# Pacing of the embedding-row gathers on the GpSimd queue in the raw-Bass DLRM tower kernel

A Trainium2 kernel in raw Bass, reviewed for correctness before it was run.

## The reference

~~~python
import numpy as np
import jax
import jax.numpy as jnp
def _softmax(x, axis=-1):
    return jax.nn.softmax(x, axis=axis)
def _gelu(x):
    return jax.nn.gelu(x, approximate=True)
def _silu(x):
    return jax.nn.silu(x)
def _sigmoid(x):
    return jax.nn.sigmoid(x)
def _layernorm(x, axis=-1, eps=1e-05):
    m = jnp.mean(x, axis=axis, keepdims=True)
    v = jnp.var(x, axis=axis, keepdims=True)
    return (x - m) / jnp.sqrt(v + eps)
def _scatter_add(tgt, idx, src, axis=0):
    return tgt.at[idx].add(src)
def _segment_sum(src, seg, n):
    return jax.ops.segment_sum(src, seg, n)
kernel_name = 'mk_dlrm_tower_d1_rec_r8_1a3c7e'
def setup_inputs(seed: int=0):
    np.random.seed(seed)
    _w = jnp.asarray
    def _rec_inputs():
        import jax
        import jax.numpy as jnp
        _tk = jax.random.key(seed)
        dense_ctx = jax.random.normal(jax.random.fold_in(_tk, 190), (1024, 16), jnp.float32)
        ids = jnp.stack([jax.random.randint(jax.random.fold_in(_tk, 200 + f), (1024,), 0, v, jnp.int32) for f, v in enumerate([12500, 1000, 1250, 12500, 1250, 1250, 125000, 1250, 1250, 1250, 1250, 1250, 1250, 125000, 12500, 1250, 125000, 1250, 1250, 1000, 12500, 12500, 12500, 1000, 1250, 1250, 12500, 1000, 1000, 1000, 1250, 1250])], axis=1)
        tbl_0 = 0.05 * jax.random.normal(jax.random.fold_in(_tk, 500 + 0), (12500, 64), jnp.float32)
        tbl_1 = 0.05 * jax.random.normal(jax.random.fold_in(_tk, 500 + 1), (1000, 64), jnp.float32)
        tbl_2 = 0.05 * jax.random.normal(jax.random.fold_in(_tk, 500 + 2), (1250, 64), jnp.float32)
        tbl_3 = 0.05 * jax.random.normal(jax.random.fold_in(_tk, 500 + 3), (12500, 64), jnp.float32)
        tbl_4 = 0.05 * jax.random.normal(jax.random.fold_in(_tk, 500 + 4), (1250, 64), jnp.float32)
        tbl_5 = 0.05 * jax.random.normal(jax.random.fold_in(_tk, 500 + 5), (1250, 64), jnp.float32)
        tbl_6 = 0.05 * jax.random.normal(jax.random.fold_in(_tk, 500 + 6), (125000, 64), jnp.float32)
        tbl_7 = 0.05 * jax.random.normal(jax.random.fold_in(_tk, 500 + 7), (1250, 64), jnp.float32)
        tbl_8 = 0.05 * jax.random.normal(jax.random.fold_in(_tk, 500 + 8), (1250, 64), jnp.float32)
        tbl_9 = 0.05 * jax.random.normal(jax.random.fold_in(_tk, 500 + 9), (1250, 64), jnp.float32)
        tbl_10 = 0.05 * jax.random.normal(jax.random.fold_in(_tk, 500 + 10), (1250, 64), jnp.float32)
        tbl_11 = 0.05 * jax.random.normal(jax.random.fold_in(_tk, 500 + 11), (1250, 64), jnp.float32)
        tbl_12 = 0.05 * jax.random.normal(jax.random.fold_in(_tk, 500 + 12), (1250, 64), jnp.float32)
        tbl_13 = 0.05 * jax.random.normal(jax.random.fold_in(_tk, 500 + 13), (125000, 64), jnp.float32)
        tbl_14 = 0.05 * jax.random.normal(jax.random.fold_in(_tk, 500 + 14), (12500, 64), jnp.float32)
        tbl_15 = 0.05 * jax.random.normal(jax.random.fold_in(_tk, 500 + 15), (1250, 64), jnp.float32)
        tbl_16 = 0.05 * jax.random.normal(jax.random.fold_in(_tk, 500 + 16), (125000, 64), jnp.float32)
        tbl_17 = 0.05 * jax.random.normal(jax.random.fold_in(_tk, 500 + 17), (1250, 64), jnp.float32)
        tbl_18 = 0.05 * jax.random.normal(jax.random.fold_in(_tk, 500 + 18), (1250, 64), jnp.float32)
        tbl_19 = 0.05 * jax.random.normal(jax.random.fold_in(_tk, 500 + 19), (1000, 64), jnp.float32)
        tbl_20 = 0.05 * jax.random.normal(jax.random.fold_in(_tk, 500 + 20), (12500, 64), jnp.float32)
        tbl_21 = 0.05 * jax.random.normal(jax.random.fold_in(_tk, 500 + 21), (12500, 64), jnp.float32)
        tbl_22 = 0.05 * jax.random.normal(jax.random.fold_in(_tk, 500 + 22), (12500, 64), jnp.float32)
        tbl_23 = 0.05 * jax.random.normal(jax.random.fold_in(_tk, 500 + 23), (1000, 64), jnp.float32)
        tbl_24 = 0.05 * jax.random.normal(jax.random.fold_in(_tk, 500 + 24), (1250, 64), jnp.float32)
        tbl_25 = 0.05 * jax.random.normal(jax.random.fold_in(_tk, 500 + 25), (1250, 64), jnp.float32)
        tbl_26 = 0.05 * jax.random.normal(jax.random.fold_in(_tk, 500 + 26), (12500, 64), jnp.float32)
        tbl_27 = 0.05 * jax.random.normal(jax.random.fold_in(_tk, 500 + 27), (1000, 64), jnp.float32)
        tbl_28 = 0.05 * jax.random.normal(jax.random.fold_in(_tk, 500 + 28), (1000, 64), jnp.float32)
        tbl_29 = 0.05 * jax.random.normal(jax.random.fold_in(_tk, 500 + 29), (1000, 64), jnp.float32)
        tbl_30 = 0.05 * jax.random.normal(jax.random.fold_in(_tk, 500 + 30), (1250, 64), jnp.float32)
        tbl_31 = 0.05 * jax.random.normal(jax.random.fold_in(_tk, 500 + 31), (1250, 64), jnp.float32)
        _rk = jax.random.fold_in(_tk, 7)
        W_top1 = 0.0441942 * jax.random.normal(jax.random.fold_in(_tk, 801), (512, 512), jnp.float32)
        W_top2 = 0.0441942 * jax.random.normal(jax.random.fold_in(_tk, 802), (512, 256), jnp.float32)
        W_top3 = 0.0625 * jax.random.normal(jax.random.fold_in(_tk, 803), (256, 1), jnp.float32)
        b_top1 = jnp.zeros((512,), jnp.float32)
        b_top2 = jnp.zeros((256,), jnp.float32)
        return (dense_ctx, ids, tbl_0, tbl_1, tbl_2, tbl_3, tbl_4, tbl_5, tbl_6, tbl_7, tbl_8, tbl_9, tbl_10, tbl_11, tbl_12, tbl_13, tbl_14, tbl_15, tbl_16, tbl_17, tbl_18, tbl_19, tbl_20, tbl_21, tbl_22, tbl_23, tbl_24, tbl_25, tbl_26, tbl_27, tbl_28, tbl_29, tbl_30, tbl_31, W_top1, b_top1, W_top2, b_top2, W_top3)
    dense_ctx, ids, tbl_0, tbl_1, tbl_2, tbl_3, tbl_4, tbl_5, tbl_6, tbl_7, tbl_8, tbl_9, tbl_10, tbl_11, tbl_12, tbl_13, tbl_14, tbl_15, tbl_16, tbl_17, tbl_18, tbl_19, tbl_20, tbl_21, tbl_22, tbl_23, tbl_24, tbl_25, tbl_26, tbl_27, tbl_28, tbl_29, tbl_30, tbl_31, W_top1, b_top1, W_top2, b_top2, W_top3 = _rec_inputs()
    def _L0_rec_setup():
        import jax, jax.numpy as jnp
        import numpy as np
        FIELDS = 32
        EMBED = 64
        PAIRS = FIELDS * (FIELDS - 1) // 2
        BATCH = 256
        key = jax.random.key(seed)
        k1, k2 = jax.random.split(key)
        x = jax.random.normal(k1, (BATCH, FIELDS, EMBED), dtype=jnp.float32)
        kernel = jax.random.normal(k2, (EMBED, PAIRS, EMBED), dtype=jnp.float32) * 0.05
        return {'x': x, 'kernel': kernel}
    _L0_rec_all = _L0_rec_setup()
    _L0_rec_in = {k: v for k, v in _L0_rec_all.items() if k in ('kernel',)}
    del _L0_rec_all
    return {'dense_ctx': dense_ctx, 'ids': ids, 'tbl_0': tbl_0, 'tbl_1': tbl_1, 'tbl_2': tbl_2, 'tbl_3': tbl_3, 'tbl_4': tbl_4, 'tbl_5': tbl_5, 'tbl_6': tbl_6, 'tbl_7': tbl_7, 'tbl_8': tbl_8, 'tbl_9': tbl_9, 'tbl_10': tbl_10, 'tbl_11': tbl_11, 'tbl_12': tbl_12, 'tbl_13': tbl_13, 'tbl_14': tbl_14, 'tbl_15': tbl_15, 'tbl_16': tbl_16, 'tbl_17': tbl_17, 'tbl_18': tbl_18, 'tbl_19': tbl_19, 'tbl_20': tbl_20, 'tbl_21': tbl_21, 'tbl_22': tbl_22, 'tbl_23': tbl_23, 'tbl_24': tbl_24, 'tbl_25': tbl_25, 'tbl_26': tbl_26, 'tbl_27': tbl_27, 'tbl_28': tbl_28, 'tbl_29': tbl_29, 'tbl_30': tbl_30, 'tbl_31': tbl_31, 'W_top1': W_top1, 'b_top1': b_top1, 'W_top2': W_top2, 'b_top2': b_top2, 'W_top3': W_top3, 'L0_rec_kernel': _L0_rec_in['kernel']}
def reference(dense_ctx, ids, tbl_0, tbl_1, tbl_2, tbl_3, tbl_4, tbl_5, tbl_6, tbl_7, tbl_8, tbl_9, tbl_10, tbl_11, tbl_12, tbl_13, tbl_14, tbl_15, tbl_16, tbl_17, tbl_18, tbl_19, tbl_20, tbl_21, tbl_22, tbl_23, tbl_24, tbl_25, tbl_26, tbl_27, tbl_28, tbl_29, tbl_30, tbl_31, W_top1, b_top1, W_top2, b_top2, W_top3, L0_rec_kernel):
    import jax
    import jax.numpy as jnp
    def _L0_rec_ref(x, kernel):
        import jax, jax.numpy as jnp
        import numpy as np
        FIELDS = 32
        EMBED = 64
        PAIRS = FIELDS * (FIELDS - 1) // 2
        BATCH = 256
        iu, ju = jnp.triu_indices(FIELDS, k=1)
        p = x[:, iu, :]
        q = x[:, ju, :]
        result = jnp.einsum('bpe,fpe,bpf->bp', p, kernel, q)
        return result
    e = jnp.stack([tbl_0[ids[:, 0]], tbl_1[ids[:, 1]], tbl_2[ids[:, 2]], tbl_3[ids[:, 3]], tbl_4[ids[:, 4]], tbl_5[ids[:, 5]], tbl_6[ids[:, 6]], tbl_7[ids[:, 7]], tbl_8[ids[:, 8]], tbl_9[ids[:, 9]], tbl_10[ids[:, 10]], tbl_11[ids[:, 11]], tbl_12[ids[:, 12]], tbl_13[ids[:, 13]], tbl_14[ids[:, 14]], tbl_15[ids[:, 15]], tbl_16[ids[:, 16]], tbl_17[ids[:, 17]], tbl_18[ids[:, 18]], tbl_19[ids[:, 19]], tbl_20[ids[:, 20]], tbl_21[ids[:, 21]], tbl_22[ids[:, 22]], tbl_23[ids[:, 23]], tbl_24[ids[:, 24]], tbl_25[ids[:, 25]], tbl_26[ids[:, 26]], tbl_27[ids[:, 27]], tbl_28[ids[:, 28]], tbl_29[ids[:, 29]], tbl_30[ids[:, 30]], tbl_31[ids[:, 31]]], axis=1)
    z = _L0_rec_ref(e, L0_rec_kernel)
    z = z.reshape(z.shape[0], -1)
    h = jnp.concatenate([z, dense_ctx], axis=1)
    h = jnp.maximum(h @ W_top1 + b_top1, 0.0)
    h = jnp.maximum(h @ W_top2 + b_top2, 0.0)
    y = h @ W_top3
    return y
_drawn_inputs = setup_inputs
def setup_inputs(seed=0):
    import zlib
    import numpy as np
    out = dict(_drawn_inputs(seed))
    spreads = {'b_top1': (0.0, 0.1), 'b_top2': (0.0, 0.1)}
    factors = {'tbl_0': 6.197,
     'tbl_1': 6.113,
     'tbl_2': 5.718,
     'tbl_3': 5.913,
     'tbl_4': 4.778,
     'tbl_5': 6.412,
     'tbl_6': 5.676,
     'tbl_7': 4.985,
     'tbl_8': 5.711,
     'tbl_9': 5.567,
     'tbl_10': 5.607,
     'tbl_11': 5.314,
     'tbl_12': 5.136,
     'tbl_13': 5.064,
     'tbl_14': 5.751,
     'tbl_15': 5.475,
     'tbl_16': 5.1,
     'tbl_17': 5.818,
     'tbl_18': 5.001,
     'tbl_19': 5.562,
     'tbl_20': 5.455,
     'tbl_21': 5.715,
     'tbl_22': 6.205,
     'tbl_23': 5.841,
     'tbl_24': 5.831,
     'tbl_25': 5.346,
     'tbl_26': 5.593,
     'tbl_27': 5.615,
     'tbl_28': 5.826,
     'tbl_29': 5.536,
     'tbl_30': 5.4,
     'tbl_31': 6.05}
    for name, (base, spread) in spreads.items():
        noise = np.random.default_rng([zlib.crc32(name.encode()), seed]).standard_normal(out[name].shape)
        drawn = base * np.exp(spread * noise) if base else spread * noise
        out[name] = jnp.asarray(drawn.astype(out[name].dtype))
    for name, factor in factors.items():
        out[name] = (out[name] * factor).astype(out[name].dtype)
    return out
~~~

## The kernel before

This version passed the check below.

~~~python
import concourse.bass as bass
from concourse import mybir
from contextlib import ExitStack
BATCH, FIELDS, EMBED, DENSE = 1024, 32, 64, 16
H1, H2 = 512, 256
P = 128
PAIRS = FIELDS * (FIELDS - 1) // 2
HALVES = 2
HB = BATCH // HALVES
BT = HB // P
PACKS = FIELDS // 2
TILE_SUMS = P // 2
ZT = H1 // P
RAW = 8
XRING = 20
TRING = 3
PRING = 10
BURST = 4
KLOADS = ((1, 3), (4, 5), (6, 7), (8, 9), (10, 11), (12, 13), (14, 15))
UNITS = [(k, m) for k in range(1, PACKS) for m in range(k + k % 2)]
NU = len(UNITS)
UNIT_COLS = [EMBED if k == m else P for k, m in UNITS]
UNIT_COL = [sum(UNIT_COLS[:u]) for u in range(NU)]
KCOLS = sum(UNIT_COLS)
SUMS = [(u, n) for u, (k, m) in enumerate(UNITS) for n in range(1 if k == m else 2)]
NS = len(SUMS)
def z_slot(s):
    return s // TILE_SUMS, s % 4, s % TILE_SUMS // 4
BURSTS = [list(range(v, v + BURST)) for v in range(0, HALVES * NU, BURST)]
NB = len(BURSTS)
def packs_due(b):
    if b >= NB:
        return []
    top = [v // NU * PACKS + UNITS[v % NU][0] for v in (BURSTS[b][0] - 1, BURSTS[b][-1]) if v >= 0]
    return list(range(top[0] + 1 if len(top) > 1 else 0, top[-1] + 1))
def phases():
    out, at, flat = [], 0, [(h, s) for h in range(HALVES) for s in range(NS)]
    for b in range(NB + 2):
        ready = min(b, NB) * BURST
        phase = []
        while at < len(flat) and flat[at][0] * NU + SUMS[flat[at][1]][0] < ready:
            phase.append(flat[at])
            at += 1
            if flat[at - 1][1] % TILE_SUMS == TILE_SUMS - 1 or flat[at - 1][1] == NS - 1:
                break
        out.append(phase)
    return out
PHASES = phases()
while not PHASES[-1]:
    PHASES.pop()
PHASES_TO = {(h, s): sum(bool(q) for q in PHASES[:b + 1]) for b, phase in enumerate(PHASES) for h, s in phase}
UNIT_SUMMED = [PHASES_TO[v // NU, max(s for s, (u, _) in enumerate(SUMS) if u == v % NU)] for v in range(HALVES * NU)]
LAST_SUM = [min(NS, (t + 1) * TILE_SUMS) - 1 for t in range(ZT)]
PIECES = 4
MLP_AFTER = {NB // 2 + 2 + piece: piece for piece in range(PIECES)}
PIECE_BANKS = (2, 2, 2, 1)
PER_HALF = sum(PIECE_BANKS)
def piece_count(h, piece):
    return h * PER_HALF + sum(PIECE_BANKS[:piece + 1])
def turns():
    out = []
    for b, burst in enumerate(BURSTS):
        out += [("unit", v) for v in burst]
        if b in MLP_AFTER:
            out.append(("piece", (0, MLP_AFTER[b])))
    return out + [("piece", (1, piece)) for piece in range(PIECES)]
TURNS = turns()
TURN_OF = {who: a for a, who in enumerate(TURNS)}
def build(nc, ids, tables, kmat, dense, w1, b1, w2, b2, w3, sel, sel_dense, ident, y):
    fp32, i32 = mybir.dt.float32, mybir.dt.int32
    ALU, ACT = mybir.AluOpType, mybir.ActivationFunctionType
    ctx = ExitStack()
    with ctx:
        def sb(name, shape, dt=fp32):
            return ctx.enter_context(nc.sbuf_tensor(name, shape, dt))
        def sem(name):
            return ctx.enter_context(nc.semaphore(name))
        ids_sb = sb("ids_sb", [P, BATCH // P, FIELDS], i32)
        ident_sb = sb("ident_sb", [P, P])
        sel_sb = sb("sel_sb", [P, 62])
        sel_dense_sb = sb("sel_dense_sb", [P, 4, 32])
        w1_sb = sb("w1_sb", [P, ZT, H1])
        w2_sb = sb("w2_sb", [P, H1 // P, H2])
        w3_sb = sb("w3_sb", [P, H2 // P])
        b1_sb = sb("b1_sb", [P, H1 // P])
        b2_sb = sb("b2_sb", [P, H2 // P])
        dense_sb = sb("dense_sb", [P, BATCH])
        k_sb = sb("k_sb", [P, KCOLS])
        raw = sb("raw", [P, RAW, BT, 2, EMBED])
        xt = sb("xt", [P, XRING, HB])
        prod = sb("prod", [P, PRING, 2, HB])
        zt = sb("zt", [P, ZT, HB])
        h1 = sb("h1", [P, H1 // P, HB])
        h2 = sb("h2", [P, H2 // P, HB])
        y_sb = sb("y_sb", [1, BATCH])
        t_ps = ctx.enter_context(nc.psum_tensor("t_ps", [P, TRING, 2, HB], fp32))
        prep_ps = ctx.enter_context(nc.psum_tensor("prep_ps", [P, HB], fp32))
        z_ps = ctx.enter_context(nc.psum_tensor("z_ps", [P, HB], fp32))
        ids_in, ident_in, sel_in, weights_in = sem("ids_in"), sem("ident_in"), sem("sel_in"), sem("weights_in")
        k_in = [sem(f"k_in{n}") for n in range(len(KLOADS))]
        gathered = [sem(f"gathered{s}") for s in range(RAW)]
        transposed, x_copied = sem("transposed"), sem("x_copied")
        t_done, prod_done, summed, z_copied = sem("t_done"), sem("prod_done"), sem("summed"), sem("z_copied")
        layer_done, layer_copied, y_stored = sem("layer_done"), sem("layer_copied"), sem("y_stored")
        block = ctx.enter_context(nc.Block())
        def half_unit(v):
            h, u = divmod(v, NU)
            k, m = UNITS[u]
            return h, u, k, m
        @block.sync
        def _(sp):
            sp.dma_start(ids_sb[:], ids).then_inc(ids_in, 16)
            sp.dma_start(ident_sb[:], ident).then_inc(ident_in, 16)
            for n, (first, last) in enumerate(KLOADS):
                us = [u for u, (k, _) in enumerate(UNITS) if first <= k <= last]
                begin, end = UNIT_COL[us[0]], UNIT_COL[us[-1]] + UNIT_COLS[us[-1]]
                sp.dma_start(k_sb[:, begin:end], kmat[:, begin:end]).then_inc(k_in[n], 16)
        @block.gpsimd
        def _(pool):
            pool.wait_ge(ids_in, 16)
            for p in range(HALVES * PACKS):
                h, k = divmod(p, PACKS)
                if p >= RAW:
                    pool.wait_ge(transposed, p - RAW + 1)
                for f in range(2):
                    for t in range(BT):
                        nc.gpsimd.indirect_dma_start(
                            raw[:, p % RAW, t, f, :], None, tables[2 * k + f],
                            bass.IndirectOffsetOnAxis(ap=ids_sb[:, h * BT + t, 2 * k + f:2 * k + f + 1], axis=0),
                        ).then_inc(gathered[p % RAW], 16)
        @block.scalar
        def _(act):
            act.dma_start(sel_sb[:], sel).then_inc(sel_in, 16)
            act.dma_start(sel_dense_sb[:], sel_dense).then_inc(sel_in, 16)
            act.dma_start(dense_sb[:], dense).then_inc(sel_in, 16)
            for dst, src in ((w1_sb, w1), (w2_sb, w2), (w3_sb, w3), (b1_sb, b1), (b2_sb, b2)):
                act.dma_start(dst[:], src).then_inc(weights_in, 16)
            def copy_x(p):
                act.wait_ge(transposed, p + 1)
                if p >= XRING:
                    act.wait_ge(prod_done, NU)
                nc.scalar.activation(xt[:, p % XRING, :], prep_ps[:], ACT.Copy).then_inc(x_copied, 1)
            def copy_z(h, t):
                act.wait_ge(summed, PHASES_TO[h, LAST_SUM[t]])
                if h:
                    act.wait_ge(layer_done, piece_count(0, 1))
                nc.scalar.activation(zt[:, t, :], z_ps[:], ACT.Copy).then_inc(z_copied, 1)
            def copy_layer(h, piece):
                slot = TURN_OF["piece", (h, piece)] % TRING
                if h == 0 and piece == 0:
                    act.wait_ge(weights_in, 80)
                for n in range(PIECE_BANKS[piece]):
                    act.wait_ge(layer_done, piece_count(h, piece) - PIECE_BANKS[piece] + n + 1)
                    if piece < 2:
                        m = 2 * piece + n
                        nc.scalar.activation(h1[:, m, :], t_ps[:, slot, n, :], ACT.Relu,
                                             bias=b1_sb[:, m:m + 1]).then_inc(layer_copied, 1)
                    elif piece == 2:
                        nc.scalar.activation(h2[:, n, :], t_ps[:, slot, n, :], ACT.Relu,
                                             bias=b2_sb[:, n:n + 1]).then_inc(layer_copied, 1)
                    else:
                        nc.scalar.activation(y_sb[:, h * HB:(h + 1) * HB], t_ps[0:1, slot, 0, :],
                                             ACT.Copy).then_inc(layer_copied, 1)
                if piece == PIECES - 1:
                    act.wait_ge(layer_copied, piece_count(h, piece))
                    act.dma_start(y[:, h * HB:(h + 1) * HB], y_sb[:, h * HB:(h + 1) * HB]).then_inc(y_stored, 16)
            for p in packs_due(0):
                copy_x(p)
            for b in range(len(PHASES)):
                if b in MLP_AFTER:
                    copy_layer(0, MLP_AFTER[b])
                for p in packs_due(b + 1):
                    copy_x(p)
                for h, s in PHASES[b]:
                    if s in LAST_SUM:
                        copy_z(h, LAST_SUM.index(s))
            for piece in range(PIECES):
                copy_layer(1, piece)
            act.wait_ge(y_stored, 16 * HALVES)
        @block.vector
        def _(dve):
            def multiply(v):
                h, u, k, m = half_unit(v)
                slot, own = TURN_OF["unit", v] % TRING, v % PRING
                here = (h * PACKS + k) % XRING
                dve.wait_ge(x_copied, h * PACKS + k + 1)
                if v >= PRING:
                    dve.wait_ge(summed, UNIT_SUMMED[v - PRING])
                dve.wait_ge(t_done, v + 1)
                if m < k:
                    nc.vector.tensor_tensor(prod[:, own], t_ps[:, slot],
                                            xt[:, here:here + 1, :].broadcast_to([P, 2, HB]),
                                            ALU.mult).then_inc(prod_done, 1)
                else:
                    before = (h * PACKS + k - 1) % XRING
                    nc.vector.tensor_tensor(prod[EMBED:P, own, 0, :], t_ps[EMBED:P, slot, 0, :],
                                            xt[EMBED:P, before, :], ALU.mult)
                    nc.vector.tensor_tensor(prod[0:EMBED, own, 0, :], t_ps[0:EMBED, slot, 1, :],
                                            xt[0:EMBED, here, :], ALU.mult).then_inc(prod_done, 1)
            for v in range(HALVES * NU):
                multiply(v)
        @block.tensor
        def _(pe):
            def take_turn(a):
                if a >= TRING:
                    kind, who = TURNS[a - TRING]
                    if kind == "unit":
                        pe.wait_ge(prod_done, who + 1)
                    else:
                        pe.wait_ge(layer_copied, piece_count(*who))
                return a % TRING
            def transform(v):
                h, u, k, m = half_unit(v)
                slot = take_turn(TURN_OF["unit", v])
                pe.wait_ge(x_copied, h * PACKS + (k if m == k else m) + 1)
                if h == 0 and any(u == UNITS.index((first, 0)) for first, _ in KLOADS):
                    pe.wait_ge(k_in[[first for first, _ in KLOADS].index(k)], 16)
                cols = slice(UNIT_COL[u], UNIT_COL[u] + UNIT_COLS[u])
                if m < k:
                    x = (h * PACKS + m) % XRING
                    nc.tensor.matmul(t_ps[:, slot, 0, :], k_sb[0:EMBED, cols], xt[0:EMBED, x, :], start=True, stop=True)
                    nc.tensor.matmul(t_ps[:, slot, 1, :], k_sb[EMBED:P, cols], xt[EMBED:P, x, :],
                                     start=True, stop=True).then_inc(t_done, 1)
                else:
                    xa, xb = ((h * PACKS + kk) % XRING for kk in (k - 1, k))
                    nc.tensor.matmul(t_ps[EMBED:P, slot, 0, :], k_sb[0:EMBED, cols], xt[0:EMBED, xa, :],
                                     start=True, stop=True)
                    nc.tensor.matmul(t_ps[0:EMBED, slot, 1, :], k_sb[EMBED:P, cols], xt[EMBED:P, xb, :],
                                     start=True, stop=True).then_inc(t_done, 1)
            def transpose_pack(p):
                pe.wait_ge(gathered[p % RAW], 128 * (p // RAW + 1))
                if p:
                    pe.wait_ge(x_copied, p)
                for t in range(BT):
                    last = nc.tensor.transpose(prep_ps[:, t * P:(t + 1) * P], raw[:, p % RAW, t, :, :], ident_sb[:])
                last.then_inc(transposed, 1)
            def feature_sums(phase):
                h, s = phase[-1]
                pe.wait_ge(prod_done, h * NU + SUMS[s][0] + 1)
                for h, s in phase:
                    u, n = SUMS[s]
                    tile, group, pos = z_slot(s)
                    if s % TILE_SUMS == 0 and h * ZT + tile:
                        pe.wait_ge(z_copied, h * ZT + tile)
                    last_tile = tile == ZT - 1
                    last = nc.tensor.matmul(z_ps[32 * group:32 * group + 32, :], sel_sb[:, 30 - 2 * pos:62 - 2 * pos],
                                            prod[:, (h * NU + u) % PRING, n, :], start=(pos == 0),
                                            stop=(pos == 15 and not last_tile))
                if s == NS - 1:
                    for group in range(4):
                        last = nc.tensor.matmul(z_ps[32 * group:32 * group + 32, :], sel_dense_sb[:, group, :],
                                                dense_sb[:, h * HB:(h + 1) * HB], start=False, stop=True)
                last.then_inc(summed, 1)
            def layer(h, piece):
                slot = take_turn(TURN_OF["piece", (h, piece)])
                if piece == 0:
                    pe.wait_ge(z_copied, (h + 1) * ZT)
                    if h == 0:
                        pe.wait_ge(weights_in, 80)
                if piece < 2:
                    for n in range(2):
                        m = 2 * piece + n
                        for t in range(ZT):
                            last = nc.tensor.matmul(t_ps[:, slot, n, :], w1_sb[:, t, m * P:(m + 1) * P], zt[:, t, :],
                                                    start=(t == 0), stop=(t == ZT - 1))
                        last.then_inc(layer_done, 1)
                elif piece == 2:
                    for n in range(2):
                        for t in range(H1 // P):
                            if n == 0:
                                pe.wait_ge(layer_copied, h * PER_HALF + t + 1)
                            last = nc.tensor.matmul(t_ps[:, slot, n, :], w2_sb[:, t, n * P:(n + 1) * P], h1[:, t, :],
                                                    start=(t == 0), stop=(t == H1 // P - 1))
                        last.then_inc(layer_done, 1)
                else:
                    for t in range(H2 // P):
                        pe.wait_ge(layer_copied, h * PER_HALF + H1 // P + t + 1)
                        last = nc.tensor.matmul(t_ps[0:1, slot, 0, :], w3_sb[:, t:t + 1], h2[:, t, :],
                                                start=(t == 0), stop=(t == H2 // P - 1))
                    last.then_inc(layer_done, 1)
            pe.wait_ge(ident_in, 16)
            for p in packs_due(0):
                transpose_pack(p)
            pe.wait_ge(sel_in, 48)
            for b in range(len(PHASES)):
                if b < NB:
                    for v in BURSTS[b]:
                        transform(v)
                if b in MLP_AFTER:
                    layer(0, MLP_AFTER[b])
                for p in packs_due(b + 1):
                    transpose_pack(p)
                if PHASES[b]:
                    feature_sums(PHASES[b])
            for piece in range(PIECES):
                layer(1, piece)
def kernel(dense_ctx, ids, W_top1, b_top1, W_top2, b_top2, W_top3, L0_rec_kernel, **tables):
    import numpy as np
    import concourse.bacc as bacc
    from concourse.bass_utils import run_bass_kernel_spmd
    def pair(i, j):
        return i * (2 * FIELDS - 1 - i) // 2 + (j - i - 1)
    k_epf = np.ascontiguousarray(np.asarray(L0_rec_kernel).transpose(2, 1, 0))
    w1 = np.asarray(W_top1)
    kmat = np.zeros((P, KCOLS), k_epf.dtype)
    w1_rows = np.zeros((ZT, P, H1), w1.dtype)
    sel = np.zeros((P, 62), np.float32)
    sel[:EMBED, 30] = 1
    sel[EMBED:, 31] = 1
    sel_dense = np.zeros((P, 4, 32), np.float32)
    for u, (k, m) in enumerate(UNITS):
        col = UNIT_COL[u]
        if m < k:
            for a in range(2):
                for c in range(2):
                    kmat[a * EMBED:(a + 1) * EMBED, col + c * EMBED:col + (c + 1) * EMBED] = \
                        k_epf[:, pair(2 * m + a, 2 * k + c)]
        else:
            kmat[:EMBED, col:col + EMBED] = k_epf[:, pair(2 * k - 2, 2 * k - 1)]
            kmat[EMBED:, col:col + EMBED] = k_epf[:, pair(2 * k, 2 * k + 1)].T
    for s, (u, n) in enumerate(SUMS):
        k, m = UNITS[u]
        tile, group, pos = z_slot(s)
        row = 32 * group + 2 * pos
        for c in range(2):
            p = pair(2 * m + n, 2 * k + c) if m < k else (pair(2 * k, 2 * k + 1), pair(2 * k - 2, 2 * k - 1))[c]
            w1_rows[tile, row + c] = w1[p]
    for d in range(DENSE):
        group, r = divmod(d, 4)
        sel_dense[d, group, 28 + r] = 1
        w1_rows[ZT - 1, 32 * group + 28 + r] = w1[PAIRS + d]
    dense = np.zeros((P, BATCH), np.asarray(dense_ctx).dtype)
    dense[:DENSE] = np.asarray(dense_ctx).T
    def tiles(a):
        a = np.asarray(a)
        return np.ascontiguousarray(a.reshape(-1, P, a.shape[1]).transpose(1, 0, 2))
    arrays = {
        "ids": np.ascontiguousarray(np.asarray(ids).reshape(BATCH // P, P, FIELDS).transpose(1, 0, 2)),
        "kmat": kmat,
        "dense": dense,
        "w1": np.ascontiguousarray(w1_rows.transpose(1, 0, 2)),
        "b1": np.ascontiguousarray(np.asarray(b_top1).reshape(-1, P).T),
        "w2": tiles(W_top2),
        "b2": np.ascontiguousarray(np.asarray(b_top2).reshape(-1, P).T),
        "w3": np.ascontiguousarray(np.asarray(W_top3).reshape(-1, P).T),
        "sel": sel,
        "sel_dense": sel_dense,
        "ident": np.eye(P, dtype=np.float32),
    }
    for f in range(FIELDS):
        arrays[f"tbl_{f}"] = np.ascontiguousarray(tables[f"tbl_{f}"])
    nc = bacc.Bacc("TRN2", target_bir_lowering=False, num_devices=1)
    aps = {n: nc.dram_tensor(n, a.shape, mybir.dt.from_np(a.dtype), kind="ExternalInput").ap()
           for n, a in arrays.items()}
    y = nc.dram_tensor("y", (1, BATCH), mybir.dt.float32, kind="ExternalOutput").ap()
    build(nc, tables=[aps.pop(f"tbl_{f}") for f in range(FIELDS)], y=y, **aps)
    r = run_bass_kernel_spmd(nc, [arrays], core_ids=[0])
    return r.results[0]["y"].reshape(BATCH, 1)
~~~

## The change

The GpSimd block gathers each pack of two embedding fields for half the batch with eight indirect DMAs into one of eight `raw` slots. The change makes the queue wait until the previous pack's eight gathers have all landed before it issues the next pack. At most one pack of gathers is then in flight, and packs arrive in the order in which TensorE transposes them. The arithmetic, the layouts and all other engines stay as they were.

~~~diff
--- before.py
+++ after.py
@@ -121,8 +121,10 @@
             for p in range(HALVES * PACKS):
                 h, k = divmod(p, PACKS)
                 if p >= RAW:
                     pool.wait_ge(transposed, p - RAW + 1)
+                if p:
+                    pool.wait_ge(gathered[(p - 1) % RAW], 128 * ((p - 1) // RAW + 1))
                 for f in range(2):
                     for t in range(BT):
                         nc.gpsimd.indirect_dma_start(
                             raw[:, p % RAW, t, f, :], None, tables[2 * k + f],
~~~

## The check

The check is the build for the chip, then a run in the instruction-level simulator with its race detector on. The run must end, and the outputs must be finite and agree with the reference within bounds. The ways it can end:

A. it passes
B. a data race: two accesses to the same memory (SBUF, PSUM or DRAM) that nothing orders, a PSUM bank conflict among them
C. a semaphore race: a wait that different increments can meet, or an increment or clear that is not ordered with a wait and can change what the wait sees
D. deadlock or hang: instructions wait on each other for ever, whether the build finds the cycle, the simulator stops, or the run times out
E. NaN or inf turns up in an output or on the way
F. wrong values: finite, but they differ from the reference by more than the check allows
G. a read of memory that was never written or still holds another tile's data, or an access out of bounds
H. the build refuses the kernel: no space, an operand or instruction that the hardware rules do not allow, or a check of the builder such as low-precision accumulation
I. the chip stops the program with an error

## The review, before the run

The only new instruction is `pool.wait_ge(gathered[(p - 1) % RAW], 128 * ((p - 1) // RAW + 1))`, run for p = 1..31. It can go wrong through a threshold never reached, a threshold met by the wrong increments, or a cycle with another engine.

**Counts.** `HB` = 512 and `BT` = 4, so each pack issues 2 × 4 = 8 gathers, each with `.then_inc(gathered[p % RAW], 16)`, which makes 128 per pack. With `RAW` = 8 and 32 packs, each semaphore serves four packs and ends at 512.
- p = 1 waits `gathered[0]` ≥ 128, which pack 0 supplies.
- p = 8 waits `gathered[7]` ≥ 128, which pack 7 supplies.
- p = 9 waits `gathered[0]` ≥ 256, which packs 0 and 8 supply.
- p = 31 waits `gathered[6]` ≥ 512, which packs 6, 14, 22 and 30 supply.

Every threshold is exactly the total issued so far on that semaphore. None is too high or a partial count. TensorE already waits with the same formula in `transpose_pack`, up to 512, so the value range is not new.

**Semaphore race.** Several DMAs in flight share a semaphore, and the Trainium skill's DMA page warns that a partial count then proves nothing. Here the wait asks for the full sum of all eight. The next increments on `gathered[(p - 1) % RAW]` belong to pack p + 7, issued later on the same queue. TensorE's wait for pack p is also safe: pack p + 8 is issued only after `transposed` ≥ p + 1, which follows that wait. Nothing clears these semaphores.

**Deadlock.** The new wait depends only on DMAs already issued by the same queue, and those wait on no engine once issued. One of their preconditions, `ids_in`, was passed earlier. The older wait, `transposed` ≥ p − 7, needs pack p − 8 transposed; its gathers precede packs p − 7 to p − 1 in program order. TensorE's transpose of pack p needs pack p's gathers and `x_copied` ≥ p, never a later gather. The new wait therefore closes no cycle. For p ≥ 20, ScalarE waits for `prod_done` ≥ `NU` = 128; units of half 0 use only packs 0 to 15, so that wait is independent of later gathers.

**Data races.** Writing `raw[:, p % RAW]` again is still guarded by `transposed`, and reading it by `gathered`. The added wait only adds ordering. The ring of eight now holds landed packs rather than packs in flight. `xt`, `prep_ps`, `prod`, `t_ps` and `z_ps` keep their handshakes; slower arrival only makes consumers wait longer at existing waits.

**Bounds and initialisation.** The `if p:` guard keeps (p − 1) from going negative. The last pack has no following GpSimd wait, but TensorE waits for it as before. Gather shapes, index columns and tables are untouched.

**Space and legality.** PSUM stays at 6 + 1 + 1 = 8 banks. SBUF stays at about 200 KiB per partition, with `k_sb` at 15872 fp32 columns the largest, under the roughly 208 KiB usable. Consecutive `wait_ge` calls before an instruction already occur in `multiply`, so two in a row on GpSimd are not a new form.

**Numerics.** No operand or summation order changes, so the result should equal that of the version that passed.

**Cost.** Each pack now exposes gather completion latency, so GpSimd runs less far ahead. This can slow the front of the kernel, with 31 extra waits in all, but it cannot plausibly exhaust a run limit.

The place that deserves the least trust is the threshold of the new wait where the ring wraps (p = 8 to 9). The numbers above close it.

A 96%, B 1%, C 1%, D 1%, E 0.2%, F 0.3%, G 0.2%, H 0.2%, I 0.1%.

Forecast: A.

## The result

The version passed the check. It also gave the right result on a Trainium2 chip.

## An earlier try

An earlier version of this change failed with a semaphore race:

~~~text
SemaphoreRace: Pool (I-72) waits for semaphore $111 gathered0 >= 16, which can be met by Pool (I-66) (incremented it to 16) and also by Pool (I-69) (incremented it to 32): on hardware the wait may pass after either.
~~~

From that version to this one:

~~~diff
--- before.py
+++ after.py
@@ -122,12 +122,10 @@
                 h, k = divmod(p, PACKS)
                 if p >= RAW:
                     pool.wait_ge(transposed, p - RAW + 1)
+                if p:
+                    pool.wait_ge(gathered[(p - 1) % RAW], 128 * ((p - 1) // RAW + 1))
                 for f in range(2):
                     for t in range(BT):
-                        if f * BT + t >= 2:
-                            pool.wait_ge(gathered[p % RAW], 128 * (p // RAW) + 16 * (f * BT + t - 1))
-                        elif p:
-                            pool.wait_ge(gathered[(p - 1) % RAW], 128 * ((p - 1) // RAW) + 16 * (7 + f * BT + t))
                         nc.gpsimd.indirect_dma_start(
                             raw[:, p % RAW, t, f, :], None, tables[2 * k + f],
                             bass.IndirectOffsetOnAxis(ap=ids_sb[:, h * BT + t, 2 * k + f:2 * k + f + 1], axis=0),
~~~

## Why

**The new wait asks for a total, not a share.** Each pack issues eight gathers (two fields times `BT` = 4), each `.then_inc(gathered[p % RAW], 16)`, so a pack is worth 128. When trip p reaches `pool.wait_ge(gathered[(p - 1) % RAW], 128 * ((p - 1) // RAW + 1))`, exactly `(p - 1) // RAW + 1` packs have been issued on that semaphore. The threshold equals everything issued on it so far. It can be met only when all of those gathers are complete.

Nothing later can help to meet it. The next pack on the same semaphore is p + 7, issued after this wait on the same queue.

**The earlier try decides this point.** It paced by single gathers: from the third gather of a pack on, it waited for `128 * (p // RAW) + 16 * (f * BT + t - 1)`. A threshold of 16 on `gathered0` arises only in pack 0 at gather index 2. Gathers 0 and 1 have been issued by then, which puts the possible total at 32.

The tool reported exactly that: the wait for 16 "can be met by Pool (I-66) (incremented it to 16) and also by Pool (I-69) (incremented it to 32)". By the same arithmetic the earlier `elif p` wait for the first gather of a pack, 112 of 128, was also partial. The message shown does not report it. The passing version replaces all of these with one wait at the full count before each pack but the first.

**TensorE's wait keeps its meaning.** `pe.wait_ge(gathered[p % RAW], 128 * (p // RAW + 1))` could be disturbed first by pack p + 8, the next on that semaphore. That pack stands behind `pool.wait_ge(transposed, p - RAW + 1)`, and the matching transposes follow TensorE's wait. The same line keeps pack p + 8 from writing a `raw` slot before its transposes have read it. The change did not touch it.

**No cycle is added.** The gathers of pack p - 1 stand before the new wait in the GpSimd code and need no other engine once issued. TensorE's transpose of pack p needs that pack's gathers and `x_copied`, never a later gather.

**Small slips (not run).**
- With `p // RAW + 1` in the threshold, trip 8 would wait for `gathered[7]` ≥ 256. Only pack 7 stands earlier in the code; pack 15, which would supply the rest, stands seven trips later on the same queue. GpSimd would wait for itself and never finish.
- With `gathered[p % RAW]` and `p // RAW + 1`, trip 1 would wait for gathers that stand just below the wait. That hangs as well.
- Without the `+ 1`, trip 1 would wait for 0 and the pacing would be lost; the existing guards should keep the results unchanged.

**Not settled.** The version without the wait also passed the check, so the wait is not shown to be needed for a right result there. No timing is shown, so neither its cost nor its benefit is known. It limits the gathers in flight to eight, but no run shows that more would have failed.

## On a chip

This version also gave the right result on a Trainium2 chip, so the pass was borne out in that run. The Trainium skill's page "DMA: Bandwidth & Descriptors" says that all 16 engines post their own +1 for a gather issued from GpSimd and that only a full count shows the data has landed; the new wait asks for full counts. How the two versions compare in speed on the chip rests on nothing shown.

## The review in hindsight

The forecast was right. The deciding step was "Every threshold is exactly the total issued so far on that semaphore. None is too high or a partial count", worked out at p = 1, 8, 9 and 31. That property separates this version from the earlier try, whose wait for 16 was made with two gathers issued. The review also named the hazard, several DMAs in flight sharing one semaphore, and closed it with the next incrementer, pack p + 7.

One line is true but does less than its heading, bounds, suggests: "The `if p:` guard keeps (p − 1) from going negative." At p = 0 the expression would give `gathered[7]` and, since -1 // 8 is -1, a threshold of 0. A wait for 0 needs no increment, so the guard avoids an empty wait and not an out-of-range index. The verdict does not depend on it.

## What to carry to other kernels

When a change adds a wait on a semaphore that several DMAs in flight increment, compare the threshold with the total issued on it before the wait in program order. If it is equal, it is enough that every later increment, from any queue, is held behind the wait. If it is lower, different DMAs can supply the count, which is a race unless something else already orders the increments it needs. If it is higher, it hangs when the missing increments stand after the wait on the same queue. For a ring of semaphores, work the threshold out at the first trip, at the wrap and at the last trip. To pace by single DMAs, give each one in flight its own semaphore, or wait only at points where the full count is due.
